# A change to a kernel

A Trainium2 kernel in raw Bass. Each change is traced through the code before it is run; then its result is given, and at the end why.

## The inputs

The reference program's inputs, by name, type and shape:

~~~text
L0_attn_x: float32 [8, 1024, 256]
L0_attn_ln_w: float32 [256]
L0_attn_ln_b: float32 [256]
L0_attn_Wq: float32 [256, 256]
L0_attn_bq: float32 [256]
L0_attn_Wk: float32 [256, 256]
L0_attn_bk: float32 [256]
L0_attn_Wv: float32 [256, 256]
L0_attn_bv: float32 [256]
L0_attn_Wo: float32 [256, 256]
L0_attn_bo: float32 [256]
L0_ffn_gate_w: float32 [256, 8]
L0_ffn_Wg: float32 [8, 256, 512]
L0_ffn_Wu: float32 [8, 256, 512]
L0_ffn_Wd: float32 [8, 512, 256]
~~~

## The kernel

This version passes the check below. Parts that the changes do not touch are left out, as marked.

~~~python
from contextlib import ExitStack
import concourse.bass as bass
import numpy as np
from concourse import mybir
ACT = mybir.ActivationFunctionType
ALU = mybir.AluOpType
AX_X = mybir.AxisListType.X
F32 = mybir.dt.float32
F32R = mybir.dt.float32r
BF16 = mybir.dt.bfloat16
U32 = mybir.dt.uint32
P = 128
LN_EPS = 1e-5
NHEAD = 16
NEXPERT = 8
DMA = 16
HPG = 4
KEYS_W = 32
NPART = 2
LANE = 64
LANES = P // LANE
NPAIR = HPG // LANES
RING = 3
PROBS = 3
KEPT = 3
SCORE_LIMIT = 78.0
# ... lines 27 to 46 stand in the diff
    NB = 8
    S = T // NB
    TT = S // P
    DC = D // P
    HALF = S // 2
    HT = HALF // P
    HD = D // NHEAD
    HR = HD // 2
    NG = NHEAD // HPG
    KT = S // P
    STEPS = NG * 2 * KT
    ROWS = 3 * HD
    SHIFT = ROWS
    FULL = ROWS + NPART
# ... lines 61 to 63 left out
    BE = NB * E
    LISTS = 2 * BE
    F = wg.shape[2]
    FC = F // P
    q_dram = nc.dram_tensor("q_parts", (NB, NPART, 2, HR, NHEAD, S), F32).ap()
    k_dram = nc.dram_tensor("k_parts", (NB, NPART, 2, HR, NHEAD, S), F32).ap()
    shift_dram = nc.dram_tensor("shift_parts", (NB, NG, NPART, HPG * KT, P), F32).ap()
    o_dram = nc.dram_tensor("o_sums", (NB, 2, NG, HPG, 2, HD, HALF), F32).ap()
    rec_dram = nc.dram_tensor("den_recs", (NB, 2, NHEAD, HALF), F32).ap()
    xn_dram = nc.dram_tensor("xn_rows", (T, D), F32).ap()
    outer = ExitStack()
    with outer:
        def sem(name):
            return outer.enter_context(nc.semaphore(name))
# ... lines 78 to 86 left out
def program(nc, ctx, g):
    (T, D, NB, S, TT, DC, HALF, HT, HD, HR, NG, KT, STEPS, ROWS, SHIFT, FULL, SCALE, E, CAP, BE, LISTS, F, FC) = (
        g[k] for k in "T D NB S TT DC HALF HT HD HR NG KT STEPS ROWS SHIFT FULL SCALE E CAP BE LISTS F FC".split())
# ... lines 90 to 93 left out
    UNITS = NB * HALVES // ST
# ... lines 95 to 97 left out
    x, out, q_dram, k_dram, shift_dram, o_dram, rec_dram, xn_dram = (
# ... lines 99 to 105 left out
    def sem(name):
        return ctx.enter_context(nc.semaphore(name))
# ... lines 108 to 113 left out
    bq_sb, bk_sb = sb("bq_sb", [P, 2]), sb("bk_sb", [P, 2])
# ... lines 115 to 117 left out
    peaks = sb("peaks", [P, 4])
# ... lines 119 to 121 left out
    xin, xn, z = (sb(n, [P, HT, D]) for n in ("xin", "xn", "z"))
    stats = sb("stats", [P, HT, 6])
    mv1, mv2 = sb("mv1", [P, HT, 2]), sb("mv2", [P, HT, 2])
    ve1, ve2 = sb("ve1", [P, HT]), sb("ve2", [P, HT])
    rstd1, rstd2 = sb("rstd1", [P, HT]), sb("rstd2", [P, HT])
    grown, offset = sb("grown", [P, KEPT, TT]), sb("offset", [P, KEPT, TT])
    xnT = sb("xnT", [P, DC, HALF])
# ... lines 129 to 132 left out
    qk = sb("qk", [P, 4, HALF])
    rot = sb("rot", [P, 4, HALF])
    square = [sb(f"square{i}", [P, HALF], BF16) for i in range(4)]
    parts = [sb(f"parts{i}", [P, NPART, 2, HALF], F32R) for i in range(2)]
    v_sb = sb("v_sb", [P, KT, D])
    q_stack = [sb(f"q_stack{i}", [P, NPAIR, S], F32R) for i in range(2)]
    k_stack = [sb(f"k_stack{i}", [P, NPAIR, S], F32R) for i in range(2)]
    v_ones = [sb(f"v_ones{i}", [P, KT, HPG, KEYS_W]) for i in range(2)]
    probs = [sb(f"probs{i}", [P, HPG, HALF]) for i in range(PROBS)]
    row_max = sb("row_max", [P, HPG * KT])
    neg_max = sb("neg_max", [HPG * KT, P])
    shift = sb("shift", [HPG * KT, NPART, P], F32R)
    o_sb = [sb(f"o_sb{i}", [P, HALF]) for i in range(2)]
    num, rec = sb("num", [P, DC, HALF]), sb("rec", [P, DC, HALF])
    den, den_rec = sb("den", [P, NHEAD * HALF // P]), sb("den_rec", [P, NHEAD * HALF // P])
    at_hi = [sb(f"at_hi{i}", [P, DC, 2 * P], F32R) for i in range(2)]
# ... lines 149 to 154 stand in the diff
    def wide(half):
        return half.rearrange("p (c n) -> p c n", c=DC)
    def tall(half):
# ... lines 158 to 181 left out
        sem(n) for n in ("row_cast", "row_added", "top_merged", "top_spread"))
# ... lines 183 to 188 left out
        sem(n) for n in ("gate_full", "up_full", "silu_done", "h_done", "h_high", "h_split"))
    down_full, y_scaled = sem("down_full"), sem("y_scaled")
    const_in, weights_in = sem("const_in"), sem("weights_in")
    ones_set, zeros_set, heads_set, passed = sem("ones_set"), sem("zeros_set"), sem("heads_set"), sem("passed")
    const_set, weights_split, weights_high = sem("const_set"), sem("weights_split"), sem("weights_high")
    x_in, xn_out = sem("x_in"), sem("xn_out")
# ... lines 195 to 201 stand in the diff
    stack_in = [sem(f"stack_in{i}") for i in range(2)]
    max_full, max_free, max_turned = sem("max_full"), sem("max_free"), sem("max_turned")
    shift_ready, shift_out, shift_in = sem("shift_ready"), sem("shift_out"), sem("shift_in")
    qk_done, exp_done = sem("qk_done"), sem("exp_done")
# ... lines 206 to 210 left out
    dve_n = Tally(sem("dve_n"), 2)
    dve_a = Tally(sem("dve_a"), 10)
    dve_b = Tally(sem("dve_b"), 2)
    dve_f = Tally(sem("dve_f"), 4)
    rotated, sq_ready, v_peaked, bound_ready = (sem(n) for n in ("rotated", "sq_ready", "v_peaked", "bound_ready"))
# ... lines 216 to 218 left out
    HPC = P // HD
    QUARTERS = S // (2 * P)
    CONSTS = 13
    CYCLES, PAIRS = STEPS // 2, STEPS * NPAIR
# ... lines 223 to 233 stand in the diff
                 19: ("qk", 1, 0), 20: ("qk", 1, 1), 21: ("qk", 1, 2), 22: ("qk", 1, 3),
                 24: ("v", 0), 25: ("v", 1), 26: ("v", 2), 27: ("v", 3), 28: ("square", 1), 29: ("peak",)}
    PREV_JOBS = {9: ("wo", 0), 15: ("wo", 1), 23: ("wo", 2), 30: ("wo", 3)}
    LAST_JOBS = {0: ("top",), 9: ("wo", 0), 15: ("wo", 1), 23: ("wo", 2), 27: ("lists",), 30: ("wo", 3)}
    END_JOBS = (("wo", 0), ("wo", 1), ("wo", 2), ("wo", 3))
    NFIRST, NNEXT = len(FIRST_JOBS), len(NEXT_JOBS) + len(PREV_JOBS)
    class Jobs:
        def __init__(self, base, by_cycle, order=None):
            self.base, self.by_cycle = base, by_cycle
            order = order or [by_cycle[c] for c in sorted(by_cycle)]
            self.offset = {job: i for i, job in enumerate(order)}
        def before(self, job):
# ... lines 246 to 251 stand in the diff
        base = b * NNEXT + (NFIRST + len(NEXT_JOBS) - NNEXT)
# ... lines 253 to 262 stand in the diff
    END_BANKS = {("wo", q): (q // 2, q % 2) for q in range(QUARTERS)}
    ROUTER_CYCLE = (9, 19)
    SPLIT_CYCLE = (7, 8, 17, 18)
    LIMIT = (SCORE_LIMIT / SCALE) ** 2
    LIMIT_BITS = int(np.float32(LIMIT).view(np.int32))
    PARTS_DMA = 2 * DMA
    STACK_DMA = 4 * LANES * DMA
# ... lines 270 to 282 left out
    def need(eng, s, value):
        if not isinstance(value, int) or value > 0:
            eng.wait_ge(s, value)
    def hold(eng, s, value):
        need(eng, s, value)
        if not isinstance(value, int):
            eng.sem_inc(passed, 1)
# ... lines 290 to 293 left out
    def passes_on(eng, *counts):
        for s, n in counts:
            eng.sem_inc(s, n)
    block = ctx.enter_context(nc.Block())
    @block.sync
    def _(sp):
        consts = ((ident_sb[:, :], g["ident"]), (row0_sb[0:BE, :], g["row0"]), (row0_sb[BE:LISTS, :], g["row0"]),
# ... lines 301 to 305 left out
                  (bq_sb[:, :], g["bq"]),
                  (bk_sb[:, :], g["bk"]),
                  (bv_sb[:, :], g["bv"].partition_broadcast(P)),
                  (bo_sb[:, :], g["bo"].partition_broadcast(P)))
        assert len(consts) == CONSTS
        for i, name in enumerate(("wq_t", "wk_t", "wv_t", "wo_t")):
# ... lines 312 to 338 stand in the diff
                hold(sp, shift_ready, u + 1)
                sp.dma_start(shift_dram[b, hg].rearrange("c t n -> t c n"), shift[:, :, :].bitcast(F32))\
                  .then_inc(shift_out, DMA)
                hold(sp, shift_out, DMA * (u + 1))
                for w in range(LANES):
                    sp.dma_start(q_stack[hg % 2][w * LANE + SHIFT:w * LANE + FULL, :, :].bitcast(F32),
                                 shift_dram[b, hg].rearrange("c (i w t) n -> w c i (t n)", i=NPAIR, w=LANES)[w])\
                      .then_inc(shift_in, DMA)
            with sp.Else():
                passes_on(sp, (shift_out, DMA), (shift_in, SHIFT_DMA))
        def store_o(b, il):
            i = b * 2 * NG + il
            hold(sp, o_copied, i + 1)
            to, of = o_dram[b, il % 2, il // 2], o_sb[il % 2]
            sp.dma_start(to[:, 1, 0, :], of[HD:P:KEYS_W, :]).then_inc(o_out[il % 2], DMA)
            for j in range(HPG):
                sp.dma_start(to[j, 0, :, :], of[j * KEYS_W:j * KEYS_W + HD, :]).then_inc(o_out[il % 2], DMA)
# ... lines 356 to 365 left out
        def load_base(d):
            hold(sp, y_out, 2 * DMA * d)
            rows = x[bass.ds(d * S, S), :].rearrange("(t p) n -> p t n", p=P)
            sp.dma_start(base[:, :, :], rows).then_inc(base_in, DMA)
        def spread_rec(d, qh):
# ... lines 371 to 374 left out
            for c in range(DC):
                src = rec_dram[d, qh, c * HPC:(c + 1) * HPC].unsqueeze(1).to_broadcast([HPC, HD, HALF])
                sp.dma_start(rec[:, c, :], src).then_inc(sums_in, DMA)
        def store_y(d, hf, jobs):
            rows = out[bass.ds(d * S, S), :].rearrange("(t p) n -> p t n", p=P)
# ... lines 380 to 382 left out
        def first_stack(n):
            hold(sp, parts_out, (n + 1) * 2 * PARTS_DMA)
            load_stack(n, 0)
        def load_weights(e):
            for raw, dram in zip(w_raw, (wg, wu, wd)):
                sp.dma_start(raw, dram[e].rearrange("(c p) n -> p c n", p=P)).then_inc(w_in, DMA)
        def attend(b, nxt, prev):
            wide = scores_wide(sp, b)
            jobs = jobs_of(b)
            shift_rows(b, 0, wide)
            if prev is not None:
                store_o(prev, 2 * NG - 1)
                load_den(prev, 1)
            hold(sp, exp_done, b * PAIRS)
            load_stack(b, 1)
# ... lines 398 to 408 stand in the diff
            if nxt is not None:
                store_parts(nxt, 0)
            else:
                sp.wait_ge(xn_out, 2 * DMA * NB)
                sp.wait_ge(side_free, jobs.base)
# ... lines 414 to 424 left out
            if nxt is not None:
                store_parts(nxt, 1)
                first_stack(nxt)
            store_o(b, 6)
            load_den(b, 0)
            load_num(b, 0)
# ... lines 431 to 440 stand in the diff
        attend(NB - 1, None, NB - 2)
        store_o(NB - 1, 2 * NG - 1)
# ... lines 443 to 452 left out
            load_weights(e)
        hold(sp, y_out, 2 * DMA * NB)
# ... lines 455 to 460 stand in the diff
        def load_x(n, th):
            hold(pool, xn_ready, 2 * n + th)
            pool.dma_start(xin[:, :, :], x[bass.ds(n * S + th * HALF, HALF), :]
                           .rearrange("(t p) n -> p t n", p=P)).then_inc(x_in, DMA)
        def deviations(n, th):
            u = 2 * n + th
            pool_a.start(u)
            for stats_done, mv, ve, rstd, rstd_done in ((stats1_done, mv1, ve1, rstd1, rstd1_done),
                                                        (stats2_done, mv2, ve2, rstd2, rstd2_done)):
                hold(pool, stats_done, u + 1)
                pool_a.mark(pool.tensor_scalar(ve[:, :], mv[:, :, 1], LN_EPS, None, ALU.add))
                pool_a.settle(pool, hold)
                pool.tensor_tensor(rstd[:, :], ve[:, :], minus_half[:, :], ALU.pow).then_inc(rstd_done, 1)
            pool_a.end()
# ... lines 475 to 481 stand in the diff
                             v_sb[:, :, hg * HPG * HD:(hg + 1) * HPG * HD]
                             .rearrange("p t (j d) -> p t j d", j=HPG)).then_inc(v_ones_ready, 1)
        def squares(n, th):
            hold(pool, rotated, 2 * n + th + 1)
            for i in range(4):
                last = pool.tensor_tensor(square[i][:, :], qk[:, i, :], qk[:, i, :], ALU.mult)
            last.then_inc(sq_ready, 1)
        def gather(unit):
            e, bp, par = unit // UNITS, unit % UNITS, unit % 2
# ... lines 491 to 494 left out
            for t in range(ST):
                pool.indirect_dma_start(xs[par][:, t, :], None, xn_dram[:, :],
                                        bass.IndirectOffsetOnAxis(ap=rows_now[bp][:, t:t + 1], axis=0))\
                    .then_inc(gathered[par], DMA)
        def scatter(unit):
            e, bp, par = unit // UNITS, unit % UNITS, unit % 2
# ... lines 501 to 507 left out
        def attend(b, nxt, prev):
# ... lines 509 to 520 left out
            if nxt is not None:
                squares(nxt, 1)
                if nxt + 1 < NB:
                    load_x(nxt + 1, 0)
                hold(pool, side_free, jobs_of(b).done(("v", KT // 2 - 1)))
# ... lines 526 to 539 stand in the diff
            attend(b, b + 1, b - 1)
        attend(NB - 1, None, NB - 2)
        pool.wait_ge(xn_out, 2 * DMA * NB)
        pool.wait_ge(parts_ready, 2 * NB)
        pool.wait_ge(top_spread, 2)
        pool.wait_ge(side_free, last_jobs.done(("lists",)))
# ... lines 546 to 551 left out
        for bp in range(UNITS):
            pool.wait_ge(scattered[bp], ST * DMA * E)
# ... lines 554 to 560 stand in the diff
            act.copy(we_hi[e % 2][m], w_raw[m]).then_inc(w_high, 1)
        def turned(unit):
            for c in range(DC):
                act.wait_ge(xt_full, DC * unit + c + 1)
                act.copy(x_hi[:, c, :], xt_ps[c]).then_inc(x_high, 1)
        def high(unit, f):
            act.wait_ge(h_done, FC * unit + f + 1)
            act.copy(h_hi[:, f, :], h[f % 2]).then_inc(h_high, 1)
# ... lines 569 to 580 left out
        def attend(b, nxt, prev):
            for s in range(STEPS):
                at = b * STEPS + s
                need(act, pv_done, at - steps_since(s) + 1)
                for i in range(NPAIR):
                    p = NPAIR * s + i
                    act.wait_ge(qk_done, b * PAIRS + p + 1)
                    act.activation(probs[probs_of(s)][:, 2 * i:2 * i + 2, :], score[ring_of(p)][:, :, :], ACT.Exp,
                                   scale=SCALE).then_inc(exp_done, 1)
                for th in range(2):
                    if nxt is not None and s == 2 * ROUTER_CYCLE[th] + 1:
                        router(jobs_of(b), th)
                for m in range(WEIGHTS):
                    if nxt is None and s == 2 * WEIGHT_CYCLE[m] + 1:
                        act.wait_ge(side_free, last_jobs.base)
                        high_weights(0, m)
# ... lines 597 to 605 stand in the diff
        attend(NB - 1, None, NB - 2)
        act.wait_ge(parts_out, NB * 2 * PARTS_DMA)
# ... lines 608 to 612 left out
    def _(pe):
        def PASSES(w):
            return (w_hi[w], zn_hi), (w_lo[w], zn_hi), (w_hi[w], zn_lo)
        def turn_half(bank, n, src, ready, th, c):
            pe.wait_ge(ready, 2 * n + th + 1)
            for t in range(HT):
# ... lines 619 to 625 stand in the diff
                                     gate_sb[:, c, :], start=c == 0, stop=c == DC - 1)
            return last
        def project(bank, n, th, k):
            w, a = ((WQ, 0), (WQ, 1), (WK, 0), (WK, 1))[k]
            pe.wait_ge(zn_ready, 2 * n + th + 1)
            for i, (wt, zt) in enumerate(PASSES(w)):
# ... lines 632 to 635 left out
        def project_v(bank, n, pair):
            pe.wait_ge(zn_ready, 2 * n + 2)
            for t2 in range(2):
                t = 2 * pair + t2
                for i, (wt, zt) in enumerate(PASSES(WV)):
                    for c in range(DC):
                        last = pe.matmul(bank[:, t2 * D:(t2 + 1) * D], zt[:, c, t * P:(t + 1) * P], wt[:, c, :],
# ... lines 643 to 649 stand in the diff
                                     start=a == 0, stop=a == 1)
# ... lines 651 to 656 stand in the diff
        def project_out(bank, d, quarter):
            pe.wait_ge(at_split, QUARTERS * d + quarter + 1)
            hi, lo = at_hi[quarter % 2], at_lo[quarter % 2]
            for t in range(2):
                for i, (at, wt) in enumerate(((hi, w_hi[WO]), (lo, w_hi[WO]), (hi, w_lo[WO]))):
# ... lines 662 to 671 left out
        def turn_lists(bank):
            pe.wait_ge(row_added, 3)
            for i, src in enumerate((row_f, gate_f)):
                for half in range(HALVES):
                    at = (HALVES * i + half) * LISTS
                    last = pe.transpose(bank[:, at:at + LISTS], src[:, half * P:(half + 1) * P], ident_sb[:, :])
            return last
        def run_job(jobs, job, n, d, bank):
# ... lines 680 to 685 stand in the diff
            elif kind == "qk":
                last = project(bank, n, *args)
            elif kind == "square":
                last = head_norms(bank, n, *args)
            elif kind == "v":
                last = project_v(bank, n, *args)
# ... lines 692 to 699 left out
            last.then_inc(side_full, 1)
        def maxima(b, hg, at):
            u, n = b * NG + hg, HPG * KT
            par = hg % 2
            need(pe, exp_done, at * NPAIR)
            for k in range(n):
# ... lines 706 to 708 left out
                rows = slice(j % LANES * LANE, j % LANES * LANE + ROWS)
# ... lines 710 to 715 left out
            pe.transpose(score[0][0:n, 0, 0:P], row_max[:, :], ident_sb[:, :]).then_inc(max_turned, 1)
            pe.wait_ge(shift_in, (u + 1) * SHIFT_DMA)
        def scores(b, s):
            hg, qh, kt = s // (2 * KT), (s // KT) % 2, s % KT
            par = hg % 2
            for i in range(NPAIR):
                p = NPAIR * s + i
                need(pe, exp_done, b * PAIRS + (p - pairs_since(p) + 1))
                for w in range(LANES):
                    rows = slice(w * LANE, w * LANE + FULL)
# ... lines 726 to 729 left out
        def weigh(b, s):
            par, kt = (s // (2 * KT)) % 2, s % KT
            if kt == 0:
                need(pe, o_copied, b * 2 * NG + s // KT)
            if s % (2 * KT) == 0:
                pe.wait_ge(v_ones_ready, b * NG + (s // (2 * KT) + 1))
            pe.wait_ge(exp_done, b * PAIRS + (NPAIR * s + NPAIR))
            for j in range(HPG):
                last = pe.matmul(o_ps[j * KEYS_W:(j + 1) * KEYS_W, :], v_ones[par][:, kt, j, :],
                                 probs[probs_of(s)][:, j, :], start=kt == 0, stop=kt == KT - 1)
            last.then_inc(pv_done, 1)
        def attend(b, nxt, prev):
            wide = scores_wide(pe, b)
            jobs = jobs_of(b)
# ... lines 744 to 749 stand in the diff
                    with pe.Else():
                        passes_on(pe, (max_full, HPG * KT), (max_turned, 1))
# ... lines 752 to 758 left out
                if c in jobs.by_cycle:
                    job = jobs.by_cycle[c]
                    pe.wait_ge(side_free, jobs.before(job))
                    run_job(jobs, job, nxt, prev, side[:, :])
# ... lines 763 to 773 stand in the diff
        for b in range(1, NB - 1):
            attend(b, b + 1, b - 1)
        attend(NB - 1, None, NB - 2)
        def turn(unit):
            pe.wait_ge(gathered[unit % 2], ST * DMA * (unit // 2 + 1))
            for c in range(DC):
                need(pe, x_split, DC * unit + c - 1)
                if unit in (2, 3):
                    pe.wait_ge(side_free, end_jobs.done(("wo", 2 * (unit - 2) + c)))
# ... lines 783 to 818 left out
        for unit in range(E * UNITS):
# ... lines 820 to 824 left out
            if unit == 0:
                pe.wait_ge(o_copied, NB * 2 * NG)
                pe.wait_ge(side_free, end_jobs.base)
            down(unit)
            for job in END_JOBS:
                if END_BANKS[job][0] == unit:
                    pe.wait_ge(x_split, DC * (unit + 1) + END_BANKS[job][1] + 1)
                    run_job(end_jobs, job, None, NB - 1, xt_ps[END_BANKS[job][1]])
    @block.vector
    def _(dve):
        def stats_of(n, src, mv, done):
            for t in range(HT):
                last = dve.bn_stats(stats[:, t, :], src[:, t, :])
            dve_n.mark(last)
            dve_n.settle(dve, hold)
            for t in range(HT):
                last = dve.bn_aggr(mv[:, t, :], stats[:, t, :])
            last.then_inc(done, 1)
        def scaled(to, src, mv, rstd, ready=None):
            for t in range(HT):
                last = dve.tensor_scalar(to[:, t, :], src[:, t, :], mv[:, t, 0:1], rstd[:, t:t + 1],
                                         ALU.subtract, ALU.mult)
            last.then_inc(ready, 1)
# ... lines 848 to 878 stand in the diff
                   .then_inc(zn_ready, 1)
        def logits(bank):
            view = bank[:, 0:HT * E].rearrange("p (t e) -> p t e", e=E)
            dve_a.mark(dve.tensor_reduce(lg_max[:, :], view, AX_X, ALU.max))
            dve_a.settle(dve)
            dve.tensor_tensor(lg[:, :, :], view, lg_max[:, :].unsqueeze(2).to_broadcast([P, HT, E]),
                              ALU.subtract).then_inc(side_free, 1)
        def affinities(n, th):
            u = 2 * n + th
            dve.wait_ge(lg_exped, u + 1)
            dve_a.mark(dve.tensor_reduce(lg_sum[:, :], lg_exp[:, :, :], AX_X, ALU.add))
            dve_a.settle(dve)
            dve_a.mark(dve.reciprocal(lg_rec[:, :], lg_sum[:, :]))
            dve_a.settle(dve)
            for t in range(HT):
                last = dve.tensor_scalar(affinity[:, t, th, bass.ds(n * E, E)], lg_exp[:, t, :],
                                         lg_rec[:, t:t + 1], None, ALU.mult)
            last.then_inc(aff_done, 1)
        def biased(bank, k):
            bias = (bq_sb, bk_sb)[k // 2]
            dve.tensor_scalar(qk[:, k, :], bank[:, :], bias[:, k % 2:k % 2 + 1], None, ALU.add)\
# ... lines 900 to 906 stand in the diff
            dve_a.mark(last)
        def rotary(s):
            dve_a.settle(dve)
            dve.tensor_tensor(qk[:, 2 * s, :], rot[:, 0, :], rot[:, 1, :], ALU.subtract)
            last = dve.tensor_tensor(qk[:, 2 * s + 1, :], rot[:, 2, :], rot[:, 3, :], ALU.add)
            if s == 0:
                dve_a.mark(last)
            else:
                last.then_inc(rotated, 1)
        def norm_peaks(bank, th):
            dve.tensor_reduce(peaks[0:2 * KEYS_W, th:th + 1], bank[0:2 * KEYS_W, :], AX_X, ALU.max)\
# ... lines 918 to 924 stand in the diff
                last.then_inc(v_peaked, 1)
        def limits(bank, n):
# ... lines 927 to 930 left out
            dve.tensor_scalar(terms[:, KEYS_W + P:KEYS_W + 2 * P], bank[0:1, 3 * P:4 * P], -LIMIT / VALUE_LIMIT, None,
                              ALU.mult).then_inc(side_free, 1)
# ... lines 933 to 935 left out
            to = bound[:, n:n + 1] if isinstance(n, int) else bound[:, bass.ds(n, 1)]
# ... lines 937 to 940 left out
            dve.sem_inc(bound_ready, 1)
            dve_f.end()
        def split(n, th, s):
            u = 2 * n + th
            if s == 0:
                need(dve, parts_out, u * PARTS_DMA)
                dve_a.settle(dve)
            else:
                dve.wait_ge(rotated, u + 1)
            to, of = parts[s], qk[:, 2 * s:2 * s + 2, :]
            dve_a.mark(dve.tensor_copy(to[:, 0, :, :], of))
            dve_a.settle(dve)
# ... lines 953 to 961 stand in the diff
            for t in range(2):
                last = dve.tensor_tensor(v_sb[:, 2 * pair + t, :], bank[:, t * D:(t + 1) * D], bv_sb[:, :], ALU.add)
            last.then_inc(side_free, 1)
        def widen(d, t):
            dve.scalar_tensor_tensor(base[:, t, :], base[:, t, :], grown[:, d % KEPT, t:t + 1], bo_sb[:, :],
                                     ALU.mult, ALU.add)
        def add_base(bank, d, quarter):
# ... lines 969 to 972 left out
            last.then_inc(side_free, 1)
        def affinities_in(bank):
            dve.tensor_copy(top_scores, bank[0:LISTS, :]).then_inc(side_free, 1)
        def order_lists():
            own, other = slice(0, BE), slice(BE, LISTS)
            dve_t.settle(dve)
            dve.tensor_copy(row_f[own, :], top_row[own, :]).then_inc(row_cast, 1)
            dve.tensor_copy(row_f[other, :], top_row[other, ::-1]).then_inc(row_cast, 1)
            dve.tensor_copy(gate_f[own, :], top_gate[own, :])
            dve.tensor_copy(gate_f[other, :], top_gate[other, ::-1]).then_inc(row_added, 1)
# ... lines 983 to 986 left out
        def merge_lists(bank):
# ... lines 988 to 1001 left out
            for half in range(HALVES):
                dve.tensor_tensor(rows_all[:, :, :, half].rearrange("p e b -> p b e"),
                                  first_rows[:, half, :].rearrange("p (b e) -> p b e", e=E),
                                  rows_of[1][:, half, :].rearrange("p (b e) -> p b e", e=E), ALU.add)\
                   .then_inc((top_spread, side_free)[half], 1)
# ... lines 1007 to 1016 left out
        def expert_unit(unit):
            e, bp, par = unit // UNITS, unit % UNITS, unit % 2
# ... lines 1019 to 1044 left out
        def take(jobs, job, n, d, bank):
            kind, args = job[0], job[1:]
            dve.wait_ge(side_full, jobs.done(job))
# ... lines 1048 to 1054 stand in the diff
                biased(bank, args[1])
            elif kind == "square":
                norm_peaks(bank, *args)
            elif kind == "v":
                values(bank, n, *args)
            elif kind == "peak":
                limits(bank, n)
            elif kind == "wo":
                add_base(bank, d, *args)
            elif kind == "lists":
                merge_lists(bank)
            else:
                affinities_in(bank)
        def copy_o(b, il):
            i = b * 2 * NG + il
            dve.wait_ge(pv_done, (i + 1) * KT)
            need(dve, o_out[il % 2], (b * NG + il // 2) * O_DMA)
            dve.tensor_copy(o_sb[il % 2][:, :], o_ps[:, :]).then_inc(o_copied, 1)
# ... lines 1073 to 1075 left out
        def quarter_split(d, quarter):
            cols = slice(quarter % 2 * 2 * P, (quarter % 2 + 1) * 2 * P)
# ... lines 1078 to 1107 left out
        def take_top(op):
            eight = slice(8 * (op // 3), 8 * (op // 3) + 8)
            if op == 0:
                dve.wait_ge(side_free, last_jobs.done(("top",)))
# ... lines 1112 to 1120 left out
        def attend(b, nxt, prev):
            wide = scores_wide(dve, b)
            jobs = jobs_of(b)
            for c in range(CYCLES):
                if c % KT == 0:
                    with dve.If(wide):
                        maxima(b, c // KT)
                    with dve.Else():
                        passes_on(dve, (max_free, HPG * KT), (dve_b.sem, dve_b.per), (shift_ready, 1))
# ... lines 1130 to 1173 left out
                if c in jobs.by_cycle:
                    take(jobs, jobs.by_cycle[c], nxt, prev, side[:, :])
                if nxt is None and c in LOW_CYCLE:
                    if c == LOW_CYCLE[0]:
# ... lines 1178 to 1187 stand in the diff
        dve.wait_ge(weights_high, 4)
        for i in range(4):
# ... lines 1190 to 1213 stand in the diff
        attend(NB - 1, None, NB - 2)
        copy_o(NB - 1, 2 * NG - 1)
        turned(0)
        for unit in range(E * UNITS):
            expert_unit(unit)
def kernel(**inputs):
# ... lines 1220 to 1223 left out
    NB, S, D = x.shape
    HD = D // NHEAD
# ... lines 1226 to 1246 left out
    args = {k: nc.dram_tensor(f"in_{k}", v.shape, mybir.dt.from_np(v.dtype), kind="ExternalInput").ap()
# ... lines 1248 to 1252 left out
~~~

## The check

Each version is built for the chip and then run in the instruction-level simulator with its race detector on. The run must end, and the outputs must be finite and agree with the reference within bounds. A version can fail by a data race, a semaphore race, a deadlock, NaN or inf, wrong values, a read of memory that it has not written, or a refusal by the build. The simulator fills memory that was never written with NaN and refuses most reads of bytes that still belong to an earlier tile. The race detector takes semaphore waits and drains, with what follows from them, as order. Queue order serves between TensorE's matmuls and transposes, except in the row-tile case below; on another engine it does not order a compute instruction's write after an earlier compute instruction's read, whatever the distance. It also counts as data races, when nothing orders them, two engines on one PSUM bank and 32-partition quadrant, reads included; two matmuls from different row tiles of one tiling mode into one bank and quadrant; and two Pool instructions in which different Q7 cores both read or both write the same 16 partitions, the cores being counted from each operand's start partition. A wait on an engine's compute instruction covers its earlier compute instructions. Most reads of SBUF or PSUM bytes last written under another tensor's name are refused, padding included.

## Change 1, to the kernel above

~~~diff
--- before.py
+++ after.py
@@ -27,20 +27,20 @@
 VALUE_LIMIT = 20.0
 class Tally:
     def __init__(self, sem, per):
-        self.sem, self.per, self.base, self.count = sem, per, 0, 0
-    def start(self, n):
-        self.base, self.count = n * self.per, 0
+        self.sem, self.per, self.base, self.count, self.limit = sem, per, 0, 0, per
+    def start(self, n, spans=1):
+        self.base, self.count, self.limit = n * self.per, 0, spans * self.per
     def mark(self, instruction):
         instruction.then_inc(self.sem, 1)
         self.count += 1
-        assert self.count <= self.per
+        assert self.count <= self.limit
     def settle(self, eng, wait=None):
         if wait:
             wait(eng, self.sem, self.base + self.count)
         else:
             eng.wait_ge(self.sem, self.base + self.count)
     def end(self):
-        assert self.count == self.per, (self.count, self.per)
+        assert self.count == self.limit, (self.count, self.limit)
 def build(nc, x, ln_w, ln_b, wq_t, wk_t, wv_t, wo_t, bq, bk, bv, bo, gate_w, wg, wu, wd,
           cos, sin, ident, row0, heads, out):
     T, D = x.shape
@@ -149,6 +149,8 @@
     at_lo = [sb(f"at_lo{i}", [P, DC, 2 * P], F32R) for i in range(2)]
     base = sb("base", [P, TT, D])
     top_scores = znT[0:LISTS, 0, :]
+    late_x, late_xn = (probs[1][:, i:i + 2, :].rearrange("p i (t n) -> p (i t) n", n=D) for i in (0, 2))
+    late_z = probs[2][:, 0:2, :].rearrange("p i (t n) -> p (i t) n", n=D)
     score = [ps(f"score{i}", [P, 2, HALF]) for i in range(RING)]
     o_ps = ps("o_ps", [P, HALF])
     side = ps("side", [P, HALF])
@@ -195,7 +197,9 @@
     stats1_done, stats2_done, rstd1_done, rstd2_done = (
         sem(n) for n in ("stats1_done", "stats2_done", "rstd1_done", "rstd2_done"))
     xn_ready, z_ready = sem("xn_ready"), sem("z_ready")
-    side_full, side_free = sem("side_full"), sem("side_free")
+    side_full, side_free, act_free = sem("side_full"), sem("side_free"), sem("act_free")
+    square_set = sem("square_set")
+    late_x_in, q_ready, early_in = sem("late_x_in"), sem("q_ready"), sem("early_in")
     zn_ready, lg_exped, aff_done = sem("zn_ready"), sem("lg_exped"), sem("aff_done")
     parts_ready, parts_out = sem("parts_ready"), sem("parts_out")
     v_ones_ready = sem("v_ones_ready")
@@ -223,11 +227,10 @@
     GROUP_PAIRS = PAIRS // NG
     EXTRA_STEP = 51
     assert EXTRA_STEP % 3 == 0 and (STEPS - 1 - EXTRA_STEP) % 3 == 0 and (PAIRS - 2) % RING == 0
-    FIRST_JOBS = (("x", 0, 0), ("x", 0, 1), ("z", 0, 0), ("z", 0, 1), ("logits", 0),
-                  ("qk", 0, 0), ("qk", 0, 1), ("qk", 0, 2), ("qk", 0, 3),
-                  ("x", 1, 0), ("x", 1, 1), ("z", 1, 0), ("z", 1, 1), ("square", 0), ("logits", 1),
-                  ("qk", 1, 0), ("qk", 1, 1), ("qk", 1, 2), ("qk", 1, 3),
-                  ("v", 0), ("v", 1), ("v", 2), ("square", 1), ("v", 3), ("peak",))
+    FIRST_JOBS = (("x", 0, 0), ("x", 0, 1), ("z", 0, 0), ("z", 0, 1), ("logits", 0), ("qk", 0, 0), ("qk", 0, 1),
+                  ("x", 1, 0), ("x", 1, 1), ("z", 1, 0), ("z", 1, 1), ("qk", 0, 2), ("qk", 0, 3), ("logits", 1),
+                  ("square", 0), ("v", 0), ("v", 1), ("v", 2), ("v", 3),
+                  ("qk", 1, 0), ("qk", 1, 1), ("qk", 1, 2), ("qk", 1, 3), ("square", 1), ("peak",))
     NEXT_JOBS = {2: ("x", 0, 0), 3: ("x", 0, 1), 4: ("z", 0, 0), 5: ("z", 0, 1), 6: ("logits", 0),
                  7: ("qk", 0, 0), 8: ("qk", 0, 1), 10: ("qk", 0, 2), 11: ("x", 1, 0), 12: ("qk", 0, 3),
                  13: ("x", 1, 1), 14: ("z", 1, 0), 16: ("z", 1, 1), 17: ("logits", 1), 18: ("square", 0),
@@ -246,6 +249,8 @@
             return self.base + self.offset[job]
         def done(self, job):
             return self.base + (self.offset[job] + 1)
+        def drained(self, job):
+            return side_free, self.done(job)
     def jobs_of(b):
         if isinstance(b, int) and b == 0:
             return Jobs(NFIRST, NEXT_JOBS)
@@ -253,10 +258,17 @@
         if isinstance(b, int) and b == NB - 1:
             return Jobs(base, LAST_JOBS)
         return Jobs(base, {**NEXT_JOBS, **PREV_JOBS})
-    first_jobs = Jobs(0, None, FIRST_JOBS)
+    def by_act(job):
+        return job[0] in ("x", "qk")
+    class FirstJobs(Jobs):
+        def drained(self, job):
+            return ((side_free, act_free)[by_act(job)],
+                    sum(by_act(other) == by_act(job) for other in FIRST_JOBS[:self.offset[job] + 1]))
+    first_jobs = FirstJobs(0, None, FIRST_JOBS)
+    NACT = sum(by_act(job) for job in FIRST_JOBS)
     last_jobs = jobs_of(NB - 1)
     end_jobs = Jobs(last_jobs.base + len(LAST_JOBS), None, END_JOBS)
-    FIRST_BANKS = (side[:, :], score[0][:, 0, :], score[0][:, 1, :], score[1][:, 0, :])
+    FIRST_BANKS = tuple(score[i][:, w, :] for i in range(RING) for w in range(2)) + (o_ps[:, :], side[:, :])
     WEIGHT_CYCLE = (20, 21, 22)
     LISTS_CYCLE = 25
     LOW_CYCLE = (28, 29, 30)
@@ -312,27 +324,32 @@
             sp.dma_start(raw_weights[i], g[name].rearrange("(c p) n -> p c n", p=P)).then_inc(weights_in, DMA)
         for to, of in consts:
             sp.dma_start(to, of).then_inc(const_in, DMA)
-        def load_stack(b, hg):
+        def load_stack(b, hg, th=None):
             par = hg % 2
+            cols = slice(0, S) if th is None else slice(th * HALF, (th + 1) * HALF)
+            loaded = early_in if th == 0 else stack_in[par]
             for w in range(LANES):
                 heads, row = slice(hg * HPG + w, (hg + 1) * HPG, LANES), w * LANE
-                sp.dma_start(q_stack[par][row:row + 2 * HD, :, :].bitcast(F32),
-                             q_dram[b, :, :, :, heads].rearrange("p a i h n -> (p a i) h n"))\
-                  .then_inc(stack_in[par], DMA)
-                sp.dma_start(q_stack[par][row + 2 * HD:row + 3 * HD, :, :].bitcast(F32),
-                             q_dram[b, 0, :, :, heads].rearrange("a i h n -> (a i) h n"))\
-                  .then_inc(stack_in[par], DMA)
-                sp.dma_start(k_stack[par][row:row + HD, :, :].bitcast(F32),
-                             k_dram[b, 0, :, :, heads].rearrange("a i h n -> (a i) h n"))\
-                  .then_inc(stack_in[par], DMA)
-                sp.dma_start(k_stack[par][row + HD:row + 3 * HD, :, :].bitcast(F32),
-                             k_dram[b, :, :, :, heads].rearrange("p a i h n -> (p a i) h n"))\
-                  .then_inc(stack_in[par], DMA)
+                sp.dma_start(q_stack[par][row:row + 2 * HD, :, cols].bitcast(F32),
+                             q_dram[b, :, :, :, heads, cols].rearrange("p a i h n -> (p a i) h n"))\
+                  .then_inc(loaded, DMA)
+                sp.dma_start(q_stack[par][row + 2 * HD:row + 3 * HD, :, cols].bitcast(F32),
+                             q_dram[b, 0, :, :, heads, cols].rearrange("a i h n -> (a i) h n"))\
+                  .then_inc(loaded, DMA)
+                sp.dma_start(k_stack[par][row:row + HD, :, cols].bitcast(F32),
+                             k_dram[b, 0, :, :, heads, cols].rearrange("a i h n -> (a i) h n"))\
+                  .then_inc(loaded, DMA)
+                sp.dma_start(k_stack[par][row + HD:row + 3 * HD, :, cols].bitcast(F32),
+                             k_dram[b, :, :, :, heads, cols].rearrange("p a i h n -> (p a i) h n"))\
+                  .then_inc(loaded, DMA)
+        def store_part(n, th, src):
+            dram = (q_dram, k_dram)[src]
+            sp.dma_start(dram[n, :, :, :, :, th * HALF:(th + 1) * HALF].rearrange("p a i h n -> (i h) (p a) n"),
+                         parts[src][:, :, :, :].bitcast(F32).rearrange("k p a n -> k (p a) n")).then_inc(parts_out, DMA)
         def store_parts(n, th):
             hold(sp, parts_ready, 2 * n + th + 1)
-            for src, dram in ((0, q_dram), (1, k_dram)):
-                sp.dma_start(dram[n, :, :, :, :, th * HALF:(th + 1) * HALF].rearrange("p a i h n -> (i h) (p a) n"),
-                             parts[src][:, :, :, :].bitcast(F32).rearrange("k p a n -> k (p a) n")).then_inc(parts_out, DMA)
+            for src in range(2):
+                store_part(n, th, src)
         def shift_rows(b, hg, wide):
             u = b * NG + hg
             with sp.If(wide):
@@ -398,11 +415,11 @@
             if prev is not None:
                 load_base(prev)
             store_o(b, 0)
+            hold(sp, exp_done, b * PAIRS + GROUP_PAIRS)
+            shift_rows(b, 1, wide)
             if prev is not None:
                 load_num(prev, 1)
                 spread_rec(prev, 1)
-            hold(sp, exp_done, b * PAIRS + GROUP_PAIRS)
-            shift_rows(b, 1, wide)
             load_stack(b, 2)
             store_o(b, 1)
             store_o(b, 2)
@@ -431,10 +448,14 @@
             spread_rec(b, 0)
             if prev is not None:
                 store_y(prev, 1, jobs)
-        sp.wait_ge(ones_set, 8)
-        store_parts(0, 0)
-        store_parts(0, 1)
-        first_stack(0)
+        sp.wait_ge(ones_set, 4)
+        for th in range(2):
+            sp.wait_ge(q_ready, th + 1)
+            store_part(0, th, 0)
+            sp.wait_ge(parts_ready, th + 1)
+            store_part(0, th, 1)
+            sp.wait_ge(parts_out, (th + 1) * PARTS_DMA)
+            load_stack(0, 0, th)
         attend(0, 1, None)
         for b in range(1, NB - 1):
             attend(b, b + 1, b - 1)
@@ -455,6 +476,7 @@
     @block.gpsimd
     def _(pool):
         pool.dma_start(xin[:, :, :], x[0:HALF, :].rearrange("(t p) n -> p t n", p=P)).then_inc(x_in, DMA)
+        pool.dma_start(late_x, x[HALF:S, :].rearrange("(t p) n -> p t n", p=P)).then_inc(late_x_in, DMA)
         pool.memset(minus_half[:, :], -0.5).then_inc(const_set, 1)
         for i in range(2):
             pool.memset(v_ones[i][:, :, :, :], 1.0).then_inc(const_set, 1)
@@ -475,7 +497,7 @@
         def store_xn(n, th):
             hold(pool, xn_ready, 2 * n + th + 1)
             out_rows = xn_dram[bass.ds(n * S + th * HALF, HALF), :].rearrange("(t p) n -> p t n", p=P)
-            pool.dma_start(out_rows, xn[:, :, :]).then_inc(xn_out, DMA)
+            pool.dma_start(out_rows, late_xn if n == 0 and th == 1 else xn[:, :, :]).then_inc(xn_out, DMA)
         def set_v(b, hg):
             hold(pool, pv_done, (b * NG + hg - 1) * 2 * KT)
             pool.tensor_copy(v_ones[hg % 2][:, :, :, 0:HD],
@@ -526,14 +548,11 @@
                 set_v(nxt, 0)
         hold(pool, const_set, 3)
         deviations(0, 0)
-        load_x(0, 1)
         store_xn(0, 0)
         deviations(0, 1)
         store_xn(0, 1)
-        squares(0, 0)
-        squares(0, 1)
         load_x(1, 0)
-        hold(pool, side_free, first_jobs.done(("v", KT // 2 - 1)))
+        hold(pool, *first_jobs.drained(("v", KT // 2 - 1)))
         set_v(0, 0)
         attend(0, 1, None)
         for b in range(1, NB - 1):
@@ -554,7 +573,7 @@
     @block.scalar
     def _(act):
         def router(jobs, th):
-            act.wait_ge(side_free, jobs.done(("logits", th)))
+            act.wait_ge(*jobs.drained(("logits", th)))
             act.activation(lg_exp[:, :, :], lg[:, :, :], ACT.Exp).then_inc(lg_exped, 1)
         def high_weights(e, m):
             act.wait_ge(w_in, WEIGHTS * DMA * (e + 1))
@@ -597,9 +616,24 @@
         act.wait_ge(weights_in, 4 * DMA)
         for i in range(4):
             act.copy(w_hi[i][:, :, :], raw_weights[i]).then_inc(weights_high, 1)
-        router(first_jobs, 0)
-        router(first_jobs, 1)
+        act.wait_ge(const_in, CONSTS * DMA)
+        for job in FIRST_JOBS:
+            bank = FIRST_BANKS[first_jobs.offset[job] % len(FIRST_BANKS)]
+            if by_act(job):
+                act.wait_ge(side_full, first_jobs.done(job))
+            if job[0] == "x":
+                act.copy(xnT[:, job[2], :], bank).then_inc(act_free, 1)
+            elif job[0] == "qk":
+                k, bias = job[2], (bq_sb, bk_sb)[job[2] // 2][:, job[2] % 2:job[2] % 2 + 1]
+                if job[1] == 1 and k == 0:
+                    act.wait_ge(parts_ready, 1)
+                    act.wait_ge(side_full, first_jobs.done(("square", 0)))
+                act.activation(square[k][:, :], bank, ACT.Square, bias=bias).then_inc(square_set, 1)
+                act.activation(qk[:, k, :], bank, ACT.Identity, bias=bias).then_inc(act_free, 1)
+            elif job[0] == "logits":
+                router(first_jobs, job[1])
         act.wait_ge(weights_split, 1)
+        act.wait_ge(xn_out, 2 * DMA)
         attend(0, 1, None)
         for b in range(1, NB - 1):
             attend(b, b + 1, b - 1)
@@ -619,7 +653,7 @@
                 last = pe.transpose(bank[:, t * P:(t + 1) * P], src[:, t, c * P:(c + 1) * P], ident_sb[:, :])
             return last
         def logits(bank, jobs, th):
-            pe.wait_ge(side_free, jobs.done(("x", th, DC - 1)))
+            pe.wait_ge(*jobs.drained(("x", th, DC - 1)))
             for t in range(HT):
                 for c in range(DC):
                     last = pe.matmul(bank[:, t * E:(t + 1) * E], xnT[:, c, t * P:(t + 1) * P],
@@ -643,7 +677,10 @@
                                          start=i == 0 and c == 0, stop=i == 2 and c == DC - 1)
             return last
         def head_norms(bank, n, th):
-            pe.wait_ge(sq_ready, 2 * n + th + 1)
+            if n == 0:
+                pe.wait_ge(square_set, 4 * th + 4)
+            else:
+                pe.wait_ge(sq_ready, 2 * (n - 1) + th + 1)
             for s in range(2):
                 for a in range(2):
                     last = pe.matmul(bank[s * KEYS_W:(s + 1) * KEYS_W, :], heads_bf[:, :], square[2 * s + a][:, :],
@@ -651,6 +688,8 @@
             return last
         def turn_peaks(bank, n):
             pe.wait_ge(v_peaked, n + 1)
+            if n == 0:
+                pe.wait_ge(*first_jobs.drained(("square", 1)))
             for c in range(4):
                 last = pe.transpose(bank[0:1, c * P:(c + 1) * P], peaks[:, c:c + 1], ident_sb[:, :])
             return last
@@ -680,6 +719,8 @@
             kind, args = job[0], job[1:]
             if kind in "xz":
                 src, ready = (xn, xn_ready) if kind == "x" else (z, z_ready)
+                if n == 0 and args[0] == 1:
+                    src = late_xn if kind == "x" else late_z
                 last = turn_half(bank, n, src, ready, *args)
             elif kind == "logits":
                 last = logits(bank, jobs, *args)
@@ -744,6 +785,8 @@
             for c in range(CYCLES):
                 if c % KT == 0:
                     hg = c // KT
+                    if b == 0 and hg == 0:
+                        pe.wait_ge(early_in, STACK_DMA)
                     pe.wait_ge(stack_in[hg % 2], (b * (NG // 2) + hg // 2 + 1) * STACK_DMA)
                     with pe.If(wide):
                         maxima(b, hg, b * STEPS + 2 * c)
@@ -763,11 +806,12 @@
         pe.wait_ge(const_in, CONSTS * DMA)
         pe.wait_ge(weights_split, 1)
         pe.wait_ge(const_set, 3)
-        pe.wait_ge(ones_set, 8)
+        pe.wait_ge(ones_set, 4)
         pe.wait_ge(heads_set, 1)
         pe.wait_ge(zeros_set, 2)
         for k, job in enumerate(FIRST_JOBS):
-            need(pe, side_free, k - (len(FIRST_BANKS) - 1))
+            if k >= len(FIRST_BANKS):
+                pe.wait_ge(*first_jobs.drained(FIRST_JOBS[k - len(FIRST_BANKS)]))
             run_job(first_jobs, job, 0, None, FIRST_BANKS[k % len(FIRST_BANKS)])
         pe.wait_ge(side_free, NFIRST)
         attend(0, 1, None)
@@ -848,31 +892,41 @@
         def norm1(n, th):
             u = 2 * n + th
             dve_n.start(u)
-            dve.wait_ge(x_in, DMA * (u + 1))
-            stats_of(n, xin, mv1, stats1_done)
+            if u == 1:
+                dve.wait_ge(late_x_in, DMA)
+                dve.wait_ge(stats2_done, 1)
+            else:
+                dve.wait_ge(x_in, DMA * max(u, 1))
+            stats_of(n, late_x if u == 1 else xin, mv1, stats1_done)
         def norm2(n, th):
             u = 2 * n + th
             dve.wait_ge(rstd1_done, u + 1)
             kept = (slice(None), n % KEPT, slice(th * HT, (th + 1) * HT))
             dve.tensor_scalar(grown[kept], rstd1[:, :], 1.0, None, ALU.add)
             dve.scalar_tensor_tensor(offset[kept], mv1[:, :, 0], -1.0, rstd1[:, :], ALU.mult, ALU.mult)
-            need(dve, xn_out, DMA * u)
-            scaled(xn, xin, mv1, rstd1, xn_ready)
+            if u > 1:
+                dve.wait_ge(xn_out, DMA * u)
+            to, of = (late_xn, late_x) if u == 1 else (xn, xin)
+            scaled(to, of, mv1, rstd1, xn_ready)
             dve.wait_ge(xn_ready, u + 1)
-            stats_of(n, xn, mv2, stats2_done)
+            stats_of(n, to, mv2, stats2_done)
+            dve_n.end()
         def norm3(n, th):
             dve.wait_ge(rstd2_done, 2 * n + th + 1)
-            scaled(z, xn, mv2, rstd2, z_ready)
-            dve_n.end()
+            if n == 0 and th == 1:
+                scaled(late_z, late_xn, mv2, rstd2, z_ready)
+            else:
+                scaled(z, xn, mv2, rstd2, z_ready)
         def turned_x(bank, th, c):
             dve.tensor_copy(xnT[:, c, :], bank[:, :]).then_inc(side_free, 1)
-        def turned_z(bank, n, th, c, done):
+        def turned_z(bank, n, th, c, drained):
             dve.tensor_scalar(znT[:, c, :], bank[:, :], lnw_sb[:, c:c + 1], lnb_sb[:, c:c + 1],
                               ALU.mult, ALU.add).then_inc(side_free, 1)
             if c == DC - 1:
                 cols = slice(th * HALF, (th + 1) * HALF)
-                dve_a.start(2 * n + th)
-                dve.wait_ge(side_free, done)
+                if n > 0:
+                    dve_a.start(2 * n + th)
+                dve.wait_ge(*drained)
                 dve_a.mark(dve.tensor_copy(zn_hi[:, :, cols], znT[:, :, :]))
                 dve_a.settle(dve)
                 dve.tensor_tensor(zn_lo[:, :, cols], znT[:, :, :], zn_hi[:, :, cols], ALU.subtract)\
@@ -900,7 +954,7 @@
                .then_inc(side_free, 1)
         def products(jobs, th, s):
             cols = slice(th * HALF, (th + 1) * HALF)
-            dve.wait_ge(side_free, jobs.done(("qk", th, 2 * s + 1)))
+            dve.wait_ge(*jobs.drained(("qk", th, 2 * s + 1)))
             a, b = qk[:, 2 * s, :], qk[:, 2 * s + 1, :]
             for i, (v, tab) in enumerate(((a, cos_sb), (b, sin_sb), (a, sin_sb), (b, cos_sb))):
                 last = dve.tensor_tensor(rot[:, i, :], v, tab[:, cols], ALU.mult)
@@ -918,7 +972,7 @@
                .then_inc(side_free, 1)
         def value_peak(jobs, i):
             if i == 0:
-                dve.wait_ge(side_free, jobs.done(("v", KT // 2 - 1)))
+                dve.wait_ge(*jobs.drained(("v", KT // 2 - 1)))
             last = dve.tensor_reduce(peaks[:, 2 + i:3 + i], v_sb[:, :, :].rearrange("p t d -> p (t d)"), AX_X,
                                      (ALU.max, ALU.min)[i])
             if i == 1:
@@ -953,9 +1007,13 @@
             last = dve.tensor_tensor(to[:, 1, :, :], of, to[:, 0, :, :], ALU.subtract)
             if s == 0:
                 dve_a.mark(last)
+                if n == 0:
+                    dve_a.settle(dve)
+                    dve.sem_inc(q_ready, 1)
             else:
                 last.then_inc(parts_ready, 1)
-                dve_a.end()
+                if n > 0:
+                    dve_a.end()
         def values(bank, n, pair):
             if pair == 0:
                 need(dve, v_ones_ready, NG * n)
@@ -1048,7 +1106,7 @@
             if kind == "x":
                 turned_x(bank, *args)
             elif kind == "z":
-                turned_z(bank, n, *args, jobs.done(job))
+                turned_z(bank, n, *args, jobs.drained(job))
             elif kind == "logits":
                 logits(bank)
             elif kind == "qk":
@@ -1178,10 +1236,8 @@
                         dve.wait_ge(parts_out, NB * 2 * PARTS_DMA)
                     low_weights(0, LOW_CYCLE.index(c))
         for i in range(2):
-            for w in range(LANES):
-                rows = slice(w * LANE + LANE // 2, (w + 1) * LANE)
-                dve.memset(k_stack[i][rows, :, :].bitcast(F32), 1.0).then_inc(ones_set, 1)
-                dve.memset(q_stack[i][rows, :, :].bitcast(F32), 0.0).then_inc(ones_set, 1)
+            dve.memset(k_stack[i][:, :, :].bitcast(F32), 1.0).then_inc(ones_set, 1)
+            dve.memset(q_stack[i][:, :, :].bitcast(F32), 0.0).then_inc(ones_set, 1)
         dve.memset(peaks[:, :], 0.0).then_inc(zeros_set, 1)
         dve.memset(terms[:, :], 0.0).then_inc(zeros_set, 1)
         norm1(0, 0)
@@ -1190,24 +1246,42 @@
             last = dve.tensor_tensor(w_lo[i][:, :, :], raw_weights[i], w_hi[i][:, :, :], ALU.subtract)
         last.then_inc(weights_split, 1)
         norm2(0, 0)
-        norm3(0, 0)
+        norm1(0, 1)
         dve.wait_ge(const_in, CONSTS * DMA)
         dve.tensor_copy(heads_bf[:, :], heads_sb[:, :]).then_inc(heads_set, 1)
         dve.wait_ge(zeros_set, 2)
-        for k, job in enumerate(FIRST_JOBS):
-            if job == ("peak",):
-                for i in range(2):
-                    value_peak(first_jobs, i)
-            take(first_jobs, job, 0, None, FIRST_BANKS[k % len(FIRST_BANKS)])
-            if job[0] == "qk" and job[2] % 2 == 1:
-                th, s = job[1], job[2] // 2
-                products(first_jobs, th, s)
-                rotary(s)
-                split(0, th, s)
-            if job[0] == "qk" and job[2] == 0:
-                affinities(0, job[1])
-            if job in (("logits", 0), ("qk", 0, 0), ("qk", 0, 2)):
-                (norm1, norm2, norm3)[(("logits", 0), ("qk", 0, 0), ("qk", 0, 2)).index(job)](0, 1)
+        dve_a.start(0, 2)
+        norm3(0, 0)
+        def first(*job):
+            take(first_jobs, job, 0, None, FIRST_BANKS[first_jobs.offset[job] % len(FIRST_BANKS)])
+        first("z", 0, 0)
+        first("z", 0, 1)
+        norm2(0, 1)
+        first("logits", 0)
+        norm3(0, 1)
+        first("z", 1, 0)
+        first("z", 1, 1)
+        for s in range(2):
+            products(first_jobs, 0, s)
+            rotary(s)
+            split(0, 0, s)
+            if s == 0:
+                affinities(0, 0)
+                first("logits", 1)
+        first("square", 0)
+        for pair in range(KT // 2):
+            first("v", pair)
+        for s in range(2):
+            products(first_jobs, 1, s)
+            rotary(s)
+            split(0, 1, s)
+            value_peak(first_jobs, s)
+        affinities(0, 1)
+        first("square", 1)
+        first("peak")
+        dve_a.end()
+        dve.wait_ge(act_free, NACT)
+        passes_on(dve, (side_free, NACT))
         attend(0, 1, None)
         for b in range(1, NB - 1):
             attend(b, b + 1, b - 1)
~~~

### Trace

1. The diff, hunk by hunk.
- Tally gains `limit` and `spans`.
- `late_x`, `late_xn` (probs[1]) and `late_z` (probs[2]) are new views.
- New semaphores: act_free, square_set, late_x_in, q_ready, early_in.
- FIRST_JOBS is reordered; `drained` and FirstJobs are added; FIRST_BANKS grows to 8.
- load_stack can load one half; store_part is split out.
- SP moves shift_rows(b, 1) ahead of load_num/spread_rec(prev, 1); its prologue is rewritten.
- Pool loads late_x, drops load_x(0,1) and squares(0,·).
- ScalarE takes the first "x" and "qk" jobs.
- PE waits change (square_set, early_in, drained, ones_set 4).
- DVE norm, turned_z, split and memsets change, and its prologue is written out.

2. Shapes. HALF fills one bank, 512 fp32, and DC is 2 (qk uses two halves per operand), so D = 256, HT = 4, S = 1024, KT = 8. `probs[1][:, 0:2, :]` is 1024 elements, viewed [P, 4, 256], the shape of xin. The views stay in the tensors probs1 and probs2, so names agree. Where raw_weights lives is left out; ScalarE's kept wait on weights_split before its first probs write does not tell which probs buffer it would be. Nothing printed shows an overlap.

3. Job counts. ScalarE owns 4 x and 8 qk jobs: NACT = 12. DVE owns 13. The DVE order z00, z01, logits0, z10, z11, logits1, square0, v0..v3, square1, peak equals FIRST_JOBS with x and qk removed, so each `drained` count names the right job. At the end `passes_on(dve, (side_free, NACT))` gives 13 + 12 = 25 = NFIRST, after `dve.wait_ge(act_free, NACT)`. Could 25 be met with a bank still being read? The 12 come after all ScalarE reads, and the 13 are attached to DVE instructions; all are needed.

4. Banks. Six score banks, o_ps and side make 8. Job k waits for job k-8: k=8 (x11) for x00, k=12 (qk03) for logits0, k=15 (v0) for x10, k=24 (peak) for v1. Each bank has one reading engine per job, and act_free sits on Identity, issued after Square on ScalarE, so it covers both reads. No collision.

5. Does the order deadlock? PE reaches x10 (k=7), needing xn_ready 2. DVE takes z00, z01 first (k=2,3 are already done), then norm2(0,1), needing rstd1_done 2, which follows norm1(0,1), issued earlier. PE z10 needs z_ready 2, after DVE's logits0 (k=4). ScalarE's router 1 waits for logits1; DVE takes it after s=0, which needs qk01 and lg_exped 1. PE's logits1 (k=13) needs act_free 6 for x11 and qk00's drain. ScalarE qk10 waits for parts_ready 1, coming from split(0,0,1), which needs qk03 (act_free 8). square1 needs square_set 8. Everything advances.

6. Buffers shared across halves. xnT: ScalarE writes x10 after side_full 8, beyond logits0 (5). qk and square: ScalarE waits for parts_ready 1 and side_full 15 before th=1. lg: DVE's affinities(0,0) waits lg_exped 1 before logits1 writes lg. lg_exp: router 1 waits on a DVE instruction later than affinities' reads. znT: between zn_lo(0) and z10 stand norm2(0,1)'s DVE settles and its xn_ready wait, which cover the read.

7. Norm state. norm1(0,1) waits for stats2_done 1 before overwriting stats. mv1 and mv2 are rewritten after `dve_n.settle`, which covers earlier DVE reads; Pool's reads precede rstd1_done 1 and rstd2_done 1, already waited for. ve and rstd on Pool follow stats_done 2, which carries the earlier DVE waits. dve_n is 2 marks per call pair, with `end` after norm2: bases 0, 2, 4.

8. dve_a. Marks per half: turned_z 1, logits 1, affinities 2, products 2, rotary 1, split 3, total 10. Two halves make 20 = spans 2 × 10, and n=1 starts at base 20. The extra settle for n == 0 adds no mark.

9. x_in. Pool no longer loads (0,1) there, so u=2 waits 32: first load plus load_x(1,0), `DMA * max(u, 1)`. load_x(1,0) holds xn_ready 2, past the xin reads. Late views: ScalarE's attend waits xn_out 32 for the store reading late_xn; its own side_full waits cover PE's reads of late_xn and late_z, and DVE's reads precede those through xn_ready and z_ready. The third xn_out DMA cannot confuse 32, since norm2(1,0) waits xn_out 32 before it.

10. Squares. ScalarE squares the unrotated qk. A rotation keeps a² + b², and head_norms adds both a, so the norms agree up to rounding. Pool now starts squares at n=1, and PE waits sq_ready 2(n-1)+th+1 = 1 first. Output bf16 is SBUF; bias is a [P, 1] operand, legal after const_in.

11. Stacks. ones_set: 2 × 2 memsets = 4, matched on SP and PE. Rows 48:50 hold 1.0 in k and 0.0 in q; loads write rows 0:48. parts_out: two DMAs of 16 per half, SP waits 32 then 64, DVE split(0,1,0) waits 32 before reusing parts. Half loads add 8 × 16 = 128 to early_in, then 128 to stack_in[0]; PE waits both. The next first_stack wait of 128 still fits.

12. Does the SP reorder block? The shift rows now come after exp_done +32, cycle 8, before load_num(prev, 1). quarter_split for quarter 2 reuses at_hi[0], which wo 0 reads at cycle 9, so its consumers should come after cycle 8; the quarter_split waits are left out. The relative order of load_num and spread_rec is kept.

13. Peaks. v_peaked now precedes square1, so turn_peaks adds drained(square 1), side_free 12. value_peak waits side_free 11, all v. Closed. Pool's set_v uses the same 11, reached only by DVE increments in order.

14. Forecast. No fault is found. The riskiest new accesses are the late views in probs[1], closed by `act.wait_ge(xn_out, 2 * DMA)` and the side_full waits; the residue is the unseen place of raw_weights and the hidden waits beside the SP reorder. A pass is expected.

Verdict before the run: it passes the check (chance of passing: 82 in 100).

### Result

The version passed the check. It also gave the right result on a Trainium2 chip.

## Why change 1 passed

A near version failed with a data race:

~~~text
RaceCondition: Single-core race (core 0)
WRITE(peaks) without proper synchronization with prior op READ(peaks) which is PE instruction #154, but this WRITE is only synchronized with PE instructions through #152.
Prior Instruction I-6375 :  PE Matmult out=[dt.float32@score0_set+128:[[1024, 1], [1, 128]]] in=[dt.float32@ident_sb_set:[[128, 128], [1, 128]], dt.float32@peaks_set+1:[[4, 128], [1, 1]]] start_tensor_calc=True stop_tensor_calc=True is_transpose=True tile_size=(128, 32) tile_position=(0, 0) 
[cut]
~~~

From that version to this one:

~~~diff
--- before.py
+++ after.py
@@ -689,4 +689,6 @@
         def turn_peaks(bank, n):
             pe.wait_ge(v_peaked, n + 1)
+            if n == 0:
+                pe.wait_ge(*first_jobs.drained(("square", 1)))
             for c in range(4):
                 last = pe.transpose(bank[0:1, c * P:(c + 1) * P], peaks[:, c:c + 1], ident_sb[:, :])
~~~

It holds because at n = 0 `turn_peaks` waits for every writer of `peaks`. In the old prologue `value_peak` ran just before the peak job, after `("square", 1)` had been taken, so `v_peaked` also covered `norm_peaks`. The new prologue calls `value_peak(first_jobs, s)` before `first("square", 1)`. `v_peaked` now says nothing about the later write of `peaks[0:2 * KEYS_W, 1:2]`.

PE's other wait at job 24 is for its bank's previous user, `("v", 1)`, at `side_free` 9. The square is the twelfth DVE job. Without the new line PE could transpose column 1 while DVE was still to write it.

The near version shows this. The read is PE #154, from `peaks_set+1` into `score0_set+128`: c = 1 of the peak job in `FIRST_BANKS[0]`. The DVE write was ordered with PE only through #152. The message does not name the writer; `norm_peaks` with th = 1 is likely, as it writes column 1 and waits only for its square's `side_full`. `pe.wait_ge(*first_jobs.drained(("square", 1)))` waits for `side_free` 12 and puts the read after that write. The deciding rule is the checker's: conflicting accesses by two engines need a wait between them. That this wait suffices follows from the code.

The trace in hindsight. The forecast was right. Step 13 decided it: "v_peaked now precedes square1, so turn_peaks adds drained(square 1), side_free 12". Recounted, z, z, logits, z, z, logits, square, four v, square gives 12, and the v jobs end at 11.

Step 14 ranked the late views above this access, but the near version's failure was in `peaks`.

Step 12 rested on the left-out `quarter_split` waits, and step 2 on the unseen place of `raw_weights`. The pass settles both for this build in the simulator; the right result on the chip came from a run there.

To carry over. When jobs are reordered, check for each semaphore that stood for several writers of one buffer whether its increment still comes after all of them; here `v_peaked` stopped covering the write of the second square job.
